# A change to a kernel

A Trainium2 kernel in raw Bass. Each change is traced through the code before it is run; then its result is given, and at the end why.

## The inputs

The reference program's inputs, by name, type and shape:

~~~text
x: float32 [64, 256, 256]
adj: int32 [64, 256, 256]
L0_gnn_W: float32 [256, 256]
L0_gnn_a: float32 [512, 1]
L0_ffn_W_in: float32 [256, 1160]
L0_ffn_conv_w: float32 [640, 4]
L0_ffn_conv_b: float32 [640]
L0_ffn_dt_bias: float32 [8]
L0_ffn_A_log: float32 [8]
L0_ffn_D: float32 [8]
L0_ffn_norm_w: float32 [512]
L0_ffn_W_out: float32 [512, 256]
L0_ffn_W_lin: float32 [256, 256]
L0_ffn_b_lin: float32 [256]
L1_gnn_adj: float32 [1]
L1_gnn_weight: float32 [4, 256, 256]
L1_gnn_bias: float32 [256]
L1_ffn_gate_w: float32 [256, 8]
L1_ffn_gate_b: float32 [8]
L1_ffn_w1: float32 [8, 256, 1024]
L1_ffn_b1: float32 [8, 1024]
L1_ffn_w2: float32 [8, 1024, 256]
L1_ffn_b2: float32 [8, 256]
~~~

## The kernel

This version passes the check below. Parts that the changes do not touch are left out, as marked.

~~~python
from contextlib import ExitStack
import concourse.bass as bass
from concourse import mybir
ALU = mybir.AluOpType
ACT = mybir.ActivationFunctionType
F32 = mybir.dt.float32
BF16 = mybir.dt.bfloat16
I32 = mybir.dt.int32
F32R = mybir.dt.float32r
AX = mybir.AxisListType
# ... lines 11 to 17 stand in the diff
        return
    eng.wait_ge(sem, n)
class Chain:
# ... lines 21 to 24 left out
    def link(self, eng, ins, b, carrier=None):
        self.n += 1
        assert self.n <= self.per
        ins.then_inc(self.sem, 1)
        eng.wait_ge(self.sem, b * self.per + self.n)
        if carrier:
            carrier(eng)
    def end(self):
        assert self.n == self.per, self.n
def graph_mamba_moe(nc, io, out):
    x_d, xt_d, adj_d, adjt_d = io["x"], io["xT"], io["adj"], io["adjT"]
    NB, N, D = x_d.shape
    T = N // P
    DK = D // P
    DIN = io["L0_ffn_W_out"].shape[0]
    H = io["L0_ffn_D"].shape[0]
    HD = DIN // H
    XB = DIN // P
    CONVC = io["L0_ffn_conv_w"].shape[0]
    TAPS = io["L0_ffn_conv_w"].shape[1]
    NS = (CONVC - DIN) // 2
    CB = CONVC // P
    R = io["L1_gnn_weight"].shape[0]
    E = io["L1_ffn_gate_w"].shape[1]
# ... lines 49 to 52 left out
    SLOTS = E * CAP
# ... lines 54 to 57 left out
    SPARE = TILES * GROUP
# ... lines 59 to 62 left out
    WUP = D // P * FF + FB
    WDN = FB * D + D
    GX = D + E
# ... lines 66 to 73 stand in the diff
        def sb(name, shape, dt=F32):
# ... lines 75 to 94 stand in the diff
        ones_row = sb("ones_row", [P, N])
        mhalf = sb("mhalf", [P, T])
        BEATS = 384
# ... lines 98 to 100 left out
        WS = GX + 2 + E
        w_gc = sb("w_gc", [P, DK, WS])
        w_in = sb("w_in", [P, DK, 2 * DIN + 2 * NS + H])
# ... lines 104 to 108 left out
        a_neg = sb("a_neg", [P, 2])
# ... lines 110 to 121 left out
        base = sb("base", [P, E])
# ... lines 123 to 130 left out
        adj = pair("adj_sb", I32, N)
        adjt = pair("adjt_sb", I32, N)
# ... lines 133 to 144 left out
        xs = sb("xs", [P, XB, N])
        zs = sb("zs", [P, XB, N])
        bT, cT = sb("bT", [NS, N]), sb("cT", [NS, N])
        dt_abs, dt_exp, dt_ln = sb("dt_abs", [P, N]), sb("dt_exp", [P, N]), sb("dt_ln", [P, N])
        dt_pos, dt, dA, cs = sb("dt_pos", [P, N]), sb("dt", [P, N]), sb("dA", [P, N]), sb("cs", [P, N])
# ... lines 150 to 156 stand in the diff
            "p (i k d) -> p i k d", i=2, k=DK)
        y, y2 = sb("y", [P, XB, N]), sb("y2", [P, XB, N])
        y2h, y2s = sb("y2h", [P, 2, N]), sb("y2s", [P, N])
        x2, x2b = pair("x2", F32, GX), pair("x2b", F32, GX)
# ... lines 161 to 167 left out
        row = sb("row", [P, T, ROW])
        lg, lg2, ge, eq, rv = (sb(n_, [P, GT, E]) for n_ in ("lg", "lg2", "ge", "eq", "rv"))
        oh = sb("oh", [P, GT, E])
        ohb = sb("ohb", [P, GT, E], BF16)
        cum, cumo, limo = (sb(n_, [P, GT, E]) for n_ in ("cum", "cumo", "limo"))
        lmax, gsum, grec, gmax, rmax, prb, slot1, lm, kept, tr1, df, kd = (
            sb(n_, [P, GT]) for n_ in
            ("lmax", "gsum", "grec", "gmax", "rmax", "prb", "slot1", "lm", "kept", "tr1", "df", "kd"))
        prk = sb("prk", [P, GT, 2])
        slot = sb("slot", [P, GT], I32)
        tid = sb("tid", [P, GT], I32)
# ... lines 179 to 211 left out
        built, rows_named, built_v, a_exp, a_ready = map(sem, ("built", "rows_named", "built_v", "a_exp", "a_ready"))
# ... lines 213 to 220 left out
        ch1, ch1b, ch2, ch3, ch4, chr_ = (Chain(sem(n_), k_) for n_, k_ in
# ... lines 222 to 231 left out
        g_made, g_ready, x_turned, xdt_ready, expo_made, decay_ready, m_ready, y_made = map(
            sem, ("g_made", "g_ready", "x_turned", "xdt_ready", "expo_made", "decay_ready",
                  "m_ready", "y_made"))
# ... lines 235 to 247 left out
        owner_ready, w_row_ready, rowi_ready, idr_in, idr_ready, ids_turned, ids_ready = map(
            sem, ("owner_ready", "w_row_ready", "rowi_ready", "idr_in", "idr_ready", "ids_turned", "ids_ready"))
# ... lines 250 to 255 stand in the diff
            return a.rearrange("(h o) -> h o", o=1)
        gb = io["L1_ffn_gate_b"].partition_broadcast(P)
# ... lines 258 to 304 left out
        def carry(eng):
            sites[0] += 1
            beat = beats[:, sites[0] % BEATS:sites[0] % BEATS + 1]
            if eng is pool_engine[0]:
                return nc.gpsimd.tensor_tensor(beat, mhalf[:, 0:1], mhalf[:, 0:1], ALU.mult)
            else:
                nc.vector.memset(beat, 0.0)
# ... lines 312 to 350 left out
        def _(sp):
# ... lines 352 to 355 left out
            def step(b1_, b2_, b3_, turn_):
# ... lines 357 to 362 left out
                if b2_ is not None:
                    need(sp, masks_ready, b2_)
                    sp.dma_start(adjt[:], adjt_v[b2_]).then_inc(adjt_in, 16)
                if b3_ is not None:
                    sp.wait_ge(x3_ready, b3_ + 1)
                    sp.dma_start(x3_v[b3_], row[:, :, 0:D]).then_inc(x3_out, 16)
                    sp.wait_ge(rstd_ready[3], b3_ + 1)
                    sp.dma_start(rows_v[b3_][:, :, 0:GX + 2], row[:, :, 0:GX + 2]).then_inc(rows_out, 16)
# ... lines 371 to 376 left out
        def _(pool):
            gp = nc.gpsimd
            pool_engine[0] = pool
            gp.memset(ones_row[:], 1.0)
            gp.memset(mhalf[:], -0.5)
            gp.memset(onesb[:], 1.0)
# ... lines 383 to 397 stand in the diff
            gp.iota(tokf[:], [[P, GT]], base=-GB * N, channel_multiplier=1, allow_small_or_imprecise_dtypes=True)
            gp.iota(tile_no[:], [[1, TILES]], base=0, channel_multiplier=0, allow_small_or_imprecise_dtypes=True)
            gp.iota(part_no[:], [[0, 1]], base=0, channel_multiplier=1, allow_small_or_imprecise_dtypes=True)
            gp.iota(steps[:], [[GROUP, TE]], base=0, channel_multiplier=0, allow_small_or_imprecise_dtypes=True)
            gp.iota(ids_init[:], [[1, (SLOTS + SPARE) // P]], base=NT,
                    channel_multiplier=(SLOTS + SPARE) // P).then_inc(built, 1)
            pool.wait_ge(built, 2)
            pool.dma_start(ids_d[0:SLOTS + SPARE, :].rearrange("(p f) o -> p (f o)", p=P), ids_init[:]).then_inc(ids_set, 16)
            def rsqrt(i, b):
                pool.wait_ge(var_ready[i], b + 1)
                gp.tensor_tensor(rstd[i][:], ve[i][:], mhalf[:], ALU.pow).then_inc(rstd_ready[i], 1)
            def place(g):
                pool.wait_ge(slot_ready, g + 1)
                carry(pool)
                for t in range(GT):
                    gp.indirect_dma_start(
                        ids_d, bass.IndirectOffsetOnAxis(slot[:, t:t + 1], 0), tid[:, t:t + 1], None,
                    ).then_inc(ids_out, 16)
            def edge_masks(first, last):
                for r in range(first, last):
                    ins = gp.tensor_scalar(masks[:, :, r, :], adjt[:], float(r + 1), None, ALU.is_equal)
                return ins
            def step(b1_, b2_, b3_, turn_):
# ... lines 421 to 436 left out
                if b1_ is not None:
# ... lines 438 to 440 left out
                    gp.tensor_scalar(noedge[:], adj[:], 0.0, NEG_BIG, ALU.is_le, ALU.mult).then_inc(noedge_ready, 1)
# ... lines 442 to 463 left out
                if b2_ is not None:
# ... lines 465 to 470 left out
                    gp.tensor_tensor(y2s[:], y2h[:, 0, :], y2h[:, 1, :], ALU.add).then_inc(y2s_ready, 1)
# ... lines 472 to 505 left out
            gp.indirect_dma_start(idr, None, ids_v, bass.IndirectOffsetOnAxis(rowi[:], 0)).then_inc(idr_in, 16)
# ... lines 507 to 517 left out
            for n in range(TILES):
                if n >= 1 and n + 1 < TILES:
                    pool.wait_ge(hid_ready, FB * n)
                    carry(pool)
                    fetch_up(n + 1)
                    pool.wait_ge(sum_ready, n)
                    carry(pool)
# ... lines 525 to 533 left out
        def _(act):
            def copy(dst, src):
                return nc.scalar.activation(dst, src, ACT.Copy)
            def tap(c, b):
                src = bank[6][:, 0:N] if c == XB else bank[3 + c // 2][:, (c % 2) * N:(c % 2 + 1) * N]
                return nc.scalar.activation(conv[:, c, :], src, ACT.Identity, bias=conv_b[:, c:c + 1],
                                            scale=conv_w[:, c, TAPS - 1:TAPS])
            act.dma_start(xT[:], xt_v[0]).then_inc(xt_in, 16)
# ... lines 542 to 547 stand in the diff
                act.wait_ge(h_made, 4 * b + i + 1)
                copy(hT[:, d, 512 * c:512 * (c + 1)], bank[6 + c][:, :]).then_inc(hT_ready, 1)
            def step(b1_, b2_, b3_, turn_):
# ... lines 551 to 554 left out
                if b2_ is not None:
                    if is_first(b2_):
                        act.wait_ge(mix_in, 16 * len(mix_loads))
                        nc.scalar.activation(a_neg[:, 0:1], a_log[:], ACT.Exp).then_inc(a_exp, 1)
                    act.wait_ge(proj_made, 5 * b2_ + 1)
                    need(act, dt_ready, b2_)
                    v = bank[6][:, N:2 * N]
                    nc.scalar.activation(dt_abs[:], v, ACT.Abs, bias=dt_b[:]).then_inc(dt_act, 1)
                    act.wait_ge(dt_act, 3 * b2_ + 1)
                    nc.scalar.activation(dt_exp[:], dt_abs[:], ACT.Exp, scale=-1.0).then_inc(dt_act, 1)
                    need(act, xs_ready, b2_)
# ... lines 566 to 572 left out
                if b3_ is not None:
                    act.wait_ge(xn2_ready, b3_ + 1)
                    need(act, h_made, 4 * b3_)
                    copy(xp[0][:], xn2[:]).then_inc(part_a, 1)
                if b2_ is not None:
                    act.wait_ge(dt_act, 3 * b2_ + 2)
                    nc.scalar.activation(dt_ln[:], dt_exp[:], ACT.Ln, bias=1.0).then_inc(dt_act, 1)
# ... lines 580 to 593 left out
                if b2_ is not None:
                    act.wait_ge(proj_made, 5 * b2_ + 4)
                    need(act, yz_ready, 2 * b2_)
# ... lines 597 to 599 left out
                if b2_ is not None:
                    act.wait_ge(conv_ready, 9 * b2_ + 3)
                    need(act, g_made, b2_)
                    nc.scalar.activation(bT[:], conv[0:NS, XB, :], ACT.Silu)
                    nc.scalar.activation(cT[:], conv[NS:P, XB, :], ACT.Silu).then_inc(bc_ready, 1)
                    act.wait_ge(conv_ready, 9 * b2_ + 9)
                    need(act, yd_ready, 2 * b2_)
                    nc.scalar.activation(xs[:], conv[:, 0:XB, :], ACT.Silu).then_inc(xs_ready, 1)
                    act.wait_ge(proj_made, 5 * b2_ + 5)
                    nc.scalar.activation(zs[:, 2:4, :], bank[2][:, :], ACT.Silu).then_inc(zs_ready, 1)
                if b1_ is not None:
                    act.wait_ge(s2_made, b1_ + 1)
                    need(act, e_ready, b1_)
                    for t in range(T):
                        ins = nc.scalar.activation(z[:, t, :], bank[7][:, 0:N], ACT.Identity, bias=s12[:, t, 0:1])
# ... lines 615 to 644 stand in the diff
                        act.wait_ge(proj_made, 5 * b2_ + 5)
                    copy(xn1T[:], bank[5][:, :]).then_inc(xn1T_ready, 1)
                if b2_ is not None:
                    need(act, y2s_ready, b2_)
# ... lines 649 to 657 left out
            def turn(n):
                for k in range(DK):
                    act.wait_ge(xg_turned, DK * n + k + 1)
                    ins = copy(xgT[:, k, :], bank[6 + k][:, 0:GROUP])
                ins.then_inc(xgT_ready, 1)
            def body(n, q, half, lap):
                act.wait_ge(up_in[q % 2], 16 * (half + 1))
                for f in range(FB):
                    act.wait_ge(up_made, FB * n + f + 1)
                    if f == 0 and not (isinstance(n, int) and n == 0):
                        need(act, down_made, TG * n)
                    nc.scalar.activation(hid(f), bank[f % 4][:, 0:GROUP], ACT.Relu,
                                         bias=b1[q % 2][:, f:f + 1]).then_inc(hid_ready, 1)
                if not (isinstance(n, int) and n == TILES - 1):
                    turn(n + 1)
            turn(0)
            tiles(act, body)
        @block.vector
        def _(dve):
            v = nc.vector
# ... lines 678 to 699 stand in the diff
                ins = v.scalar_tensor_tensor(w_gc[:, k, GX + 2:WS], bank[6][:, 0:E], -1.0 / D, gate_w[:, k, :], ALU.mult,
                                             ALU.add)
            ins.then_inc(gwc_ready, 1)
            dve.wait_ge(w_sum_made, 1)
            for k in range(DK):
                ins = v.scalar_tensor_tensor(w_gc[:, k, 0:D], bank[4][:, 0:D], -1.0 / D, w_gat[:, k, 0:D], ALU.mult,
                                             ALU.add)
# ... lines 707 to 711 left out
            carry(dve)
            for i in range(2):
                for k in range(DK):
                    v.tensor_tensor_reduce(junk[:, i, k, :], w_gc[:, k, 0:D], a_bc[:, i, :], 1.0, 0.0, ALU.mult,
                                           ALU.add, w_gc[:, k, GX + i:GX + i + 1])
            dve.wait_ge(gat_more_ready, 1)
            dve.wait_ge(more_sum_made, 1)
            for k in range(DK):
                ins = v.scalar_tensor_tensor(w_gc[:, k, D:GX], bank[4][:, D:GX], -1.0 / D, w_gat[:, k, D:GX], ALU.mult,
                                             ALU.add)
            ins.then_inc(w_gc_ready, 1)
            def deviation(i, src, chain, b):
                for t in range(T):
                    ins = v.bn_stats(stats[i][:, t, :], src[:, t, 0:D])
                chain.link(dve, ins, b, carry)
                for t in range(T):
                    ins = v.bn_aggr(mv[i][:, t, :], stats[i][:, t, :])
                chain.link(dve, ins, b)
                v.tensor_scalar(ve[i][:], mv[i][:, :, 1], EPS, None, ALU.add).then_inc(var_ready[i], 1)
            def normalise(i, dst, src, done, b):
                dve.wait_ge(rstd_ready[i], b + 1)
                for t in range(T):
                    ins = v.tensor_scalar(dst[:, t, :], src[:, t, 0:D], mv[i][:, t, 0:1], rstd[i][:, t:t + 1],
                                          ALU.subtract, ALU.mult)
                ins.then_inc(done, 1)
            def taps(blocks, b):
                first = {XB: 0, 0: 3, 2: 6}[blocks[0]]
                for k in range(1, TAPS):
                    for c in blocks:
                        src = bank[6][:, 0:N] if c == XB else bank[3 + c // 2][:, (c % 2) * N:(c % 2 + 1) * N]
                        ins = v.scalar_tensor_tensor(conv[:, c, k:N], src[:, 0:N - k], conv_w[:, c, TAPS - 1 - k:TAPS - k],
                                                     conv[:, c, k:N], ALU.mult, ALU.add)
                    ins.then_inc(conv_ready, 1)
# ... lines 745 to 753 stand in the diff
                chr_.start()
                dve.wait_ge(lg_in, GB * g + GB)
                lk(v.tensor_reduce(lmax[:], lg[:], AX.X, ALU.max))
                v.tensor_tensor(lg2[:], lg[:], three(lmax), ALU.subtract).then_inc(lg_ready, 1)
                dve.wait_ge(ge_ready, g + 1)
                v.tensor_reduce(gsum[:], ge[:], AX.X, ALU.add)
                lk(v.tensor_reduce(gmax[:], ge[:], AX.X, ALU.max))
                v.reciprocal(grec[:], gsum[:])
                lk(v.tensor_tensor(eq[:], ge[:], three(gmax), ALU.is_equal))
# ... lines 763 to 765 left out
                need(dve, cum_made, g)
                v.tensor_tensor(ohb[:], rev[:], three(rmax), ALU.is_equal).then_inc(oh_ready, 1)
                v.tensor_tensor(oh[:], rev[:], three(rmax), ALU.is_equal)
                need(dve, ids_out, 16 * GT * g)
                lk(v.tensor_scalar(tokf[:], tokf[:], float(GB * N), None, ALU.add))
                v.tensor_copy(tid[:], tokf[:])
                v.tensor_scalar(tr1[:], tokf[:], float(SLOTS + SPARE + 1), None, ALU.add)
            def counts(g):
                lk = lambda ins: chr_.link(dve, ins, g)
# ... lines 775 to 777 left out
                v.tensor_tensor(base[:], base[:], bank[7][:, GT * E:(GT + 1) * E], ALU.add).then_inc(base_ready, 1)
# ... lines 779 to 791 left out
            def remainder(b):
                dve.wait_ge(part_a, b + 1)
                v.tensor_tensor(xp[1][:], xn2[:], xp_hi, ALU.subtract).then_inc(part_v, 1)
            def step(b1_, b2_, b3_, turn_):
# ... lines 796 to 802 left out
                if b2_ is not None:
# ... lines 804 to 806 left out
                    v.tensor_scalar(dt_pos[:], bank[6][:, N:2 * N], dt_b[:], 0.0, ALU.add, ALU.max)
# ... lines 808 to 810 left out
                if b2_ is not None:
# ... lines 812 to 814 left out
                    if is_first(b2_):
                        dve.wait_ge(w_proj_made, 1)
                        for k in range(2):
# ... lines 818 to 831 stand in the diff
                    v.scalar_tensor_tensor(cs3[:], cs_m[:], less_mid[:], cs_r[:], ALU.mult,
                                           ALU.add).then_inc(cs_ready, 1)
                if b1_ is not None:
# ... lines 835 to 837 left out
                    ch1.link(dve, ins, b1_, carry)
                    dve.wait_ge(noedge_ready, b1_ + 1)
                    carry(dve)
                    for t in range(T):
                        ins = v.tensor_tensor_reduce(e[:, t, :], z[:, t, :], noedge[:, t, :], 1.0, -3e38, ALU.add,
                                                     ALU.max, emax[:, t:t + 1])
                    ch1.link(dve, ins, b1_)
# ... lines 845 to 850 left out
                if is_first(b2_):
                    dve.wait_ge(more_made, 1)
                    v.tensor_copy(w_rel[:, :, :, D:GX], bank[6][:, REL:REL + R * DK * E].rearrange(
                        "p (r k e) -> p r k e", r=R, k=DK))
# ... lines 855 to 865 stand in the diff
                if g_ is not None:
                    slots(g_)
                if b2_ is not None:
                    weigh(range(0, 2), b2_)
                if b1_ is not None:
                    dve.wait_ge(prob_ready, 2 * b1_ + 2)
                    ch1.link(dve, v.reciprocal(rsum[:], esum[:]), b1_)
# ... lines 873 to 884 left out
                    for t in range(T):
                        ins = v.scalar_tensor_tensor(x1[:, t, :], bank[t][:, 0:GX], rsum[:, t:t + 1],
                                                     x[:, t, :], ALU.mult, ALU.add)
# ... lines 888 to 894 left out
                if b2_ is not None:
                    for u in range(2):
                        dve.wait_ge(y_made, 2 * b2_ + 1 + u)
                        for j in (2 * u, 2 * u + 1):
                            ins = v.scalar_tensor_tensor(y[:, j, :], xs[:, j, :], d_col[:, j:j + 1],
                                                         bank[2 + u][:, (j % 2) * N:(j % 2 + 1) * N], ALU.mult,
                                                         ALU.add)
# ... lines 902 to 905 left out
                if b3_ is not None:
                    dve.wait_ge(gy_made, b3_ + 1)
# ... lines 908 to 914 stand in the diff
                    best_expert(g_)
                elif b3_ is not None:
                    dve.wait_ge(x3_ready, b3_ + 1)
                    deviation(3, row[:, :, 0:D], ch4, b3_)
                if b2_ is not None:
                    dve.wait_ge(out_made, b2_ + 1)
                    v.tensor_scalar(ve[4][:], bank[5][:, 0:T], 1.0 / DIN, EPS, ALU.mult, ALU.add).then_inc(var_ready[4], 1)
                if g_ is not None and b3_ is not None:
                    dve.wait_ge(x3_ready, b3_ + 1)
                    deviation(3, row[:, :, 0:D], ch4, b3_)
                if b2_ is not None:
# ... lines 926 to 928 left out
                    for t in range(T):
                        ins = v.scalar_tensor_tensor(x2[:, t, :], bank[(4, 2)[t]][:, 0:GX], rstd[4][:, t:t + 1],
                                                     x1b[:, t, :], ALU.mult, ALU.add)
# ... lines 932 to 967 left out
            v.tensor_scalar(w_row[:], owner[:], part_no[:], None, ALU.add).then_inc(w_row_ready, 1)
# ... lines 969 to 982 left out
            def body(n, q, half, lap):
# ... lines 984 to 1004 left out
                v.tensor_tensor(yo[i], yo[i], xg[q][:, :, 0:D], ALU.add).then_inc(yo_ready, 1)
# ... lines 1006 to 1008 left out
        def _(pe):
            mm, turn = nc.tensor.matmul, nc.tensor.transpose
# ... lines 1011 to 1045 left out
            def relate(t, relations):
                for r in relations:
                    for d in range(DK):
                        ins = mm(bank[6 + t][:, 0:GX], hT[:, d, r * N + t * P:r * N + (t + 1) * P],
                                 w_rel[:, r, d, :], start=r == 0 and d == 0, stop=r == R - 1 and d == DK - 1)
                return ins
            def count(g):
                pe.wait_ge(oh_ready, g + 1)
                mm(bank[7][:, 0:E], triub[:], ohb[:, 0, :], start=True, stop=True)
                mm(bank[7][:, E:(GT + 1) * E], onesb[:], ohb[:, 0:1, :].broadcast_to([P, GT, E]), start=True,
                   stop=False, skip_group_check=True)
                mm(bank[7][:, E:GT * E], triub[:], ohb[:, 1:GT, :], start=False, stop=False, skip_group_check=True)
                for j in range(1, GT):
                    ins = mm(bank[7][:, (j + 1) * E:(GT + 1) * E], onesb[:],
                             ohb[:, j:j + 1, :].broadcast_to([P, GT - j, E]), start=False, stop=j == GT - 1,
                             skip_group_check=True)
                ins.then_inc(cum_made, 1)
            def expo(heads, b):
                pe.wait_ge(cs_ready, b + 1)
                for h in heads:
                    if h == 0:
                        pe.wait_ge(zs_ready, 2 * b + 2)
                    elif h == 1:
# ... lines 1069 to 1088 stand in the diff
            def step(b1_, b2_, b3_, turn_):
                if b2_ is not None:
                    if is_first(b2_):
                        pe.wait_ge(mix_in, 16 * len(mix_loads))
                    pe.wait_ge(xn1T_ready, b2_ + 1)
                    need(pe, yd_ready, 2 * b2_)
                    if b3_ is not None:
                        need(pe, x3_ready, b3_)
                    project(bank[6][:, 0:N], DIN + DIN)
                    for k in range(DK):
                        ins = mm(bank[6][:, N:2 * N], w_dt[:, k, :], xn1T[:, k, :], start=k == 0, stop=k == DK - 1)
                    ins.then_inc(proj_made, 1)
                    for u in range(2):
                        if u == 1:
                            need(pe, x2_ready, b2_)
# ... lines 1104 to 1125 left out
                if b3_ is not None:
# ... lines 1127 to 1133 left out
                    for d in range(DK):
                        for c in range(2):
# ... lines 1136 to 1141 left out
                            for part in range(2):
                                if d == 0 and c == 0 and part == 1:
                                    pe.wait_ge(part_v, b3_ + 1)
                                for t in range(T):
                                    ins = mm(bank[6 + c][:, :], xp[part][:, t, d * P:(d + 1) * P],
# ... lines 1147 to 1153 left out
                if b1_ is not None:
# ... lines 1155 to 1157 left out
                    for t in range(T):
                        ins = mm(bank[7][:, t * P:(t + 1) * P], s12[:, t, 1:2].broadcast_to([P, P]), identf[:],
                                 start=True, stop=True)
                    ins.then_inc(s2_made, 1)
                if b3_ is not None:
                    relate(0, range(2, R))
                if b2_ is not None:
# ... lines 1165 to 1180 stand in the diff
                    for c in range(XB):
                        for k in range(DK):
                            mm(bank[6][:, PROJ + c * E:PROJ + (c + 1) * E], w_outT[:, k, c * P:(c + 1) * P],
                               w_lin[:, k, D:GX], start=k == 0, stop=k == DK - 1)
                    pe.wait_ge(rel_in, 16 * len(rel_loads))
                    for r in range(R):
                        for i in range(DK):
                            for k in range(DK):
                                j = REL + (r * DK + i) * E
# ... lines 1190 to 1195 stand in the diff
                    relate(1, range(0, 2))
                if b1_ is not None:
                    pe.wait_ge(wh_ready, b1_ + 1)
                    for t in range(T):
                        pe.wait_ge(prob_ready, 2 * b1_ + t + 1)
                        for k in range(T):
                            ins = turn(bank[0][:, k * N + t * P:k * N + (t + 1) * P], prob[:, t, k * P:(k + 1) * P],
                                       identf[:])
                    ins.then_inc(prob_turned, 1)
                if is_first(b1_):
                    pe.wait_ge(w_out_scaled, 1)
                    for k in range(DK):
                        for c in range(XB):
                            ins = turn(bank[2 + k][:, c * P:(c + 1) * P], w_out[:, c, k * P:(k + 1) * P], identf[:])
                    ins.then_inc(w_out_turned, 1)
                    for i in range(DK):
                        for k in range(DK):
                            mm(bank[6][:, (3 + i) * E:(4 + i) * E], w_linT[:, k, i * P:(i + 1) * P], gwc[:, k, :],
                               start=k == 0, stop=k == DK - 1)
                    for i in range(2):
                        for k in range(DK):
                            ins = mm(bank[6][:, (5 + i) * E:(6 + i) * E], b_cols[:, i, k:k + 1].broadcast_to([P, P]),
# ... lines 1218 to 1224 stand in the diff
                    for t in range(T):
                        for k in range(T):
                            ins = mm(bank[t][:, 0:GX], probT[:, k, t * P:(t + 1) * P], wh[:, k, :],
                                     start=k == 0, stop=k == T - 1)
                    ins.then_inc(hp_made, 1)
                if b2_ is not None:
                    expo(range(4, H), b2_)
                if b3_ is not None:
                    relate(1, range(2, 3))
                if b1_ is not None and not is_last(b1_):
# ... lines 1235 to 1241 stand in the diff
                            for i in range(2):
                                h = 2 * j + i
                                ins = mm(bank[2 + j // 2][HD * i:HD * (i + 1), (j % 2) * N + t * P:(j % 2 + 1) * N],
                                         xdt[:, t, h * HD:(h + 1) * HD], decay[:, h, first:past], start=t == 0,
                                         stop=True, skip_group_check=t == 1)
                        if j % 2:
                            ins.then_inc(y_made, 1)
# ... lines 1249 to 1253 left out
                for t in range(T):
                    if b2_ is not None:
                        for j in range(XB):
                            if t == 0 and j % 2 == 0:
                                pe.wait_ge(yz_ready, 2 * b2_ + 1 + j // 2)
                            ins = mm(bank[(4, 2)[t]][:, 0:GX], y[:, j, t * P:(t + 1) * P], w_proj[:, j, :],
# ... lines 1260 to 1322 left out
def kernel(**inputs):
# ... lines 1324 to 1342 left out
    for name, a in given.items():
        arrays[f"in_{name}"] = a
        io[name] = nc.dram_tensor(f"in_{name}", a.shape, mybir.dt.from_np(a.dtype), kind="ExternalInput").ap()
# ... lines 1346 to 1352 left out
~~~

## The check

Each version is built for the chip and then run in the instruction-level simulator with its race detector on. The run must end, and the outputs must be finite and agree with the reference within bounds. A version can fail by a data race, a semaphore race, a deadlock, NaN or inf, wrong values, a read of memory that it has not written, or a refusal by the build. The simulator fills memory that was never written with NaN and refuses most reads of bytes that still belong to an earlier tile.

## Change 1, to the kernel above

~~~diff
--- before.py
+++ after.py
@@ -11,7 +11,7 @@
 P = 128
 EPS = 1e-5
 NEG_BIG = -9000000000000000.0
-NEG_MASK = -1e30
+TINY, MASKED = 2.0 ** -120, -2.0 ** 60
 SLOPE = 0.2
 def need(eng, sem, n):
     if isinstance(n, int) and n <= 0:
@@ -66,8 +66,9 @@
     ROW = GX + 4
     assert T == 2 and DK == 2 and XB == 4 and CB == XB + 1 and H == 2 * XB and 2 * NS == P
     assert R == 4 and E == 8 and CAP % GROUP == 0 and NT % GROUP == 0 and D % P == 0 and TILES <= P and NB % GB == 0 and NB >= 3 * GB
-    EXPO = (2, 5, 3, 4)
+    EXPO = (2, 3, 4, 5)
     TRI = N + P
+    GW = TRI + T * H
     ctx = ExitStack()
     with ctx:
         ctx.enter_context(nc.allow_non_contiguous_dma(reason="a few small vectors, one value to a partition"))
@@ -75,20 +76,22 @@
             return ctx.enter_context(nc.sbuf_tensor(name, shape, dt))
         def sem(name):
             return ctx.enter_context(nc.semaphore(name))
-        bank = [ctx.enter_context(nc.psum_tensor(f"bank{i}", [P, 512], F32)) for i in range(6)]
-        bank67 = ctx.enter_context(nc.psum_tensor("bank67", [P, 2, 512], F32))
-        bank += [bank67[:, i, :] for i in range(2)]
+        banks = ctx.enter_context(nc.psum_tensor("bank", [P, 8, 512], F32))
+        bank = [banks[:, i, :] for i in range(8)]
         rows_d = nc.dram_tensor("token_rows", [NT, ROW], F32, kind="Internal").ap()
         ids_d = nc.dram_tensor("slot_ids", [SLOTS + SPARE + NT, 1], I32, kind="Internal").ap()
         identf = sb("identf", [P, P])
-        identb = sb("identb", [P, P], BF16)
         onesb = sb("onesb", [P, P], BF16)
         triub = sb("triub", [P, P], BF16)
-        negmask = sb("negmask", [P, P], BF16)
         sel = sb("sel", [P, H // 4, P], BF16)
         selneg = sb("selneg", [P, H // 4, N], BF16)
         row_no = sb("row_no", [P, 1], I32)
-        row_head, row_quad, row_part = (sb(n_, [P, 1], I32) for n_ in ("row_head", "row_quad", "row_part"))
+        row_head, row_quad, row_part, row_mark = (sb(n_, [P, 1], I32) for n_ in
+                                                  ("row_head", "row_quad", "row_part", "row_mark"))
+        mark, named, used, minus_used, spare = (sb(n_, [P, 1]) for n_ in ("mark", "named", "used", "minus_used", "spare"))
+        raise_by, mask_by, first_mark, low, again = (sb(n_, [P, 1]) for n_ in
+                                                     ("raise_by", "mask_by", "first_mark", "low", "again"))
+        factors = sb("factors", [P, N])
         head_off = sb("head_off", [P, 1])
         mine, mine_neg = sb("mine", [P, H // 4]), sb("mine_neg", [P, H // 4])
         less_hi, less_mid = sb("less_hi", [P, 1]), sb("less_mid", [P, 1])
@@ -150,7 +153,8 @@
         cs3 = sb("cs3", [P, N], BF16)
         cs_h, cs_r, cs_m = sb("cs_h", [P, N], BF16), sb("cs_r", [P, N]), sb("cs_m", [P, N], BF16)
         xdt = pair("xdt", F32, DIN)
-        g = sb("g", [P, TRI + T * H])
+        place_no, marked = dt_abs[:], dt_exp[:, 0:P]
+        g, causal = sb("g", [P, GW]), sb("causal", [P, GW])
         dtT = g[:, TRI:TRI + T * H].rearrange("p (t h) -> p t h", t=T)
         decay = sb("decay", [P, H, TRI])
         junk = decay[:, :, :].rearrange("p h n -> p (h n)")[:, 0:2 * DK * D].rearrange(
@@ -250,6 +254,7 @@
         xgn_ready, xg_turned, xgT_ready, up_made, hid_ready, down_made, sum_ready, yo_ready = map(
             sem, ("xgn_ready", "xg_turned", "xgT_ready", "up_made", "hid_ready", "down_made", "sum_ready", "yo_ready"))
         che, chp = Chain(sem("dve_expert"), 5), Chain(sem("dve_plan"), 10)
+        expo_banks = banks[:, 2:4, :], banks[:, 4:6, :]
         def by_tile(a):
             return a.rearrange("(t p) d -> p t d", p=P)
         def col(a):
@@ -383,15 +388,16 @@
             gp.memset(prk[:], 0.0)
             for a, v in ((cpos, 1e4), (cneg, -1e4), (czero, 0.0)):
                 gp.memset(a[:], v)
-            gp.memset(negmask[:], 0.0)
-            gp.memset(identb[:], 0.0)
+            gp.memset(causal[:], 1.0)
             gp.memset(identf[:], 0.0).then_inc(built, 1)
             pool.wait_ge(built, 1)
-            for a in (identf, identb):
-                gp.affine_select(a[:], a[:], [[-1, P]], ALU.not_equal, 1.0, base=0, channel_multiplier=1)
+            gp.affine_select(identf[:], identf[:], [[-1, P]], ALU.not_equal, 1.0, base=0, channel_multiplier=1)
             gp.affine_select(triub[:], onesb[:], [[1, P]], ALU.is_ge, 0.0, base=0, channel_multiplier=-1)
-            gp.affine_select(negmask[:], negmask[:], [[1, P]], ALU.is_ge, NEG_MASK, base=0, channel_multiplier=-1)
+            for first in (0, N):
+                gp.affine_select(causal[:, first:first + P], causal[:, first:first + P], [[1, P]], ALU.is_ge, 0.0, base=0,
+                                 channel_multiplier=-1)
             gp.iota(row_no[:], [[0, 1]], base=0, channel_multiplier=1)
+            gp.iota(place_no, [[0, T], [1, P]], base=0, channel_multiplier=0, allow_small_or_imprecise_dtypes=True)
             gp.iota(base[:], [[CAP, E]], base=0, channel_multiplier=0, allow_small_or_imprecise_dtypes=True)
             gp.iota(lim[:], [[0, GT], [CAP, E]], base=CAP, channel_multiplier=0, allow_small_or_imprecise_dtypes=True)
             gp.iota(rev[:], [[0, GT], [-1, E]], base=E, channel_multiplier=0, allow_small_or_imprecise_dtypes=True)
@@ -542,6 +548,12 @@
             def gate_exponents(g):
                 act.wait_ge(lg_ready, g + 1)
                 nc.scalar.activation(ge[:], lg2[:], ACT.Exp).then_inc(ge_ready, 1)
+            def exponentials(j, b):
+                act.wait_ge(expo_made, 8 * b + 2 * j + 2)
+                if j == 0:
+                    need(act, y_made, 2 * b)
+                nc.scalar.activation(decay[:, 2 * j:2 * j + 2, :], expo_banks[j % 2][:, :, 0:TRI],
+                                     ACT.Exp).then_inc(decay_ready, 1)
             def h_part(i, b):
                 d, c = i // 2, i % 2
                 need(act, gy_made, b)
@@ -615,30 +627,26 @@
                     ins.then_inc(z_ready, 1)
                     need(act, hp_made, b1_)
                     need(act, x1_ready, b1_)
-                    for t in range(T):
-                        copy(x[:, t, D:GX], bank[t][:, GX + 2:WS])
+                    copy(x[:, :, D:GX], banks[:, 0:T, GX + 2:WS])
+                    for t in range(T):
                         ins = nc.scalar.activation(wh[:, t, :], bank[t][:, 0:GX], ACT.Copy, scale=rstd[0][:, t:t + 1])
                     ins.then_inc(wh_ready, 1)
                 nc.scalar.preload_act_table(ACT.Exp)
-                if b2_ is not None:
-                    act.wait_ge(g_made, b2_ + 1)
-                    need(act, m_ready, 4 * b2_)
-                    copy(g[:], bank[5][:, 0:TRI + T * H]).then_inc(g_ready, 1)
                 if b1_ is not None:
                     act.wait_ge(e_ready, b1_ + 1)
                     need(act, prob_turned, b1_)
                     for t in range(T):
                         nc.scalar.activation(prob[:, t, :], e[:, t, :], ACT.Exp, bias=nmax[:, t:t + 1],
                                              accum_out=esum[:, t:t + 1]).then_inc(prob_ready, 1)
+                if b2_ is not None:
+                    exponentials(0, b2_)
+                if b1_ is not None:
                     act.wait_ge(prob_turned, b1_ + 1)
                     need(act, hp_made, b1_)
                     copy(probT[:], bank[0][:, :]).then_inc(probT_ready, 1)
                 if b2_ is not None:
-                    for h in range(H):
-                        act.wait_ge(expo_made, 8 * b2_ + h + 1)
-                        if h == 0:
-                            need(act, y_made, 2 * b2_)
-                        nc.scalar.activation(decay[:, h, :], bank[EXPO[h % 4]][:, 0:TRI], ACT.Exp).then_inc(decay_ready, 1)
+                    for j in range(1, H // 2):
+                        exponentials(j, b2_)
                 if b1_ is not None:
                     act.wait_ge(xn1_turned, b1_ + 1)
                     if b2_ is not None:
@@ -678,22 +686,48 @@
             dve.wait_ge(built, 2)
             v.tensor_scalar(row_head[:], row_no[:], H - 1, None, ALU.bitwise_and)
             v.tensor_scalar(row_quad[:], row_no[:], 5, None, ALU.logical_shift_right)
+            v.tensor_scalar(row_mark[:], row_no[:], 31, 2, ALU.bitwise_and, ALU.logical_shift_left)
             v.tensor_scalar(row_part[:], row_no[:], 3, 3, ALU.logical_shift_right,
                             ALU.bitwise_and).then_inc(rows_named, 1)
             dve.wait_ge(rows_named, 1)
-            v.tensor_tensor(head_off[:], row_head[:], row_quad[:], ALU.subtract)
-            v.tensor_scalar(less_hi[:], row_part[:], 1.0, -1.0, ALU.is_ge, ALU.mult)
-            v.tensor_scalar(less_mid[:], row_part[:], 2.0, -1.0, ALU.is_ge, ALU.mult).then_inc(rows_named, 1)
+            v.tensor_copy(mark[:], row_mark[:])
+            v.tensor_scalar(named[:], row_part[:], 3.0, None, ALU.is_lt)
+            v.tensor_tensor(head_off[:], row_head[:], row_quad[:], ALU.subtract).then_inc(rows_named, 1)
             dve.wait_ge(rows_named, 2)
+            carry(dve)
             for u in range(H // 4):
-                v.tensor_scalar(mine[:, u:u + 1], head_off[:], 4.0 * u, None, ALU.is_equal)
-                ins = v.tensor_scalar(mine_neg[:, u:u + 1], head_off[:], 4.0 * u, -1.0, ALU.is_equal, ALU.mult)
+                ins = v.tensor_scalar(mine[:, u:u + 1], head_off[:], 4.0 * u, named[:], ALU.is_equal, ALU.mult)
             ins.then_inc(rows_named, 1)
             dve.wait_ge(rows_named, 3)
+            v.tensor_scalar(mine_neg[:], mine[:], -1.0, None, ALU.mult)
+            v.tensor_tensor(used[:], mine[:, 0:1], mine[:, 1:2], ALU.add).then_inc(rows_named, 1)
+            dve.wait_ge(rows_named, 4)
+            v.tensor_scalar(minus_used[:], used[:], -1.0, None, ALU.mult)
+            v.tensor_scalar(spare[:], used[:], -1.0, 1.0, ALU.mult, ALU.add).then_inc(rows_named, 1)
+            dve.wait_ge(rows_named, 5)
+            carry(dve)
+            v.tensor_scalar(less_hi[:], row_part[:], 1.0, minus_used[:], ALU.is_ge, ALU.mult)
+            v.tensor_scalar(less_mid[:], row_part[:], 2.0, minus_used[:], ALU.is_ge, ALU.mult)
+            v.tensor_scalar(first_mark[:], mark[:], 0.0, spare[:], ALU.is_equal, ALU.mult)
+            v.tensor_scalar(raise_by[:], spare[:], 1.0 / TINY, None, ALU.mult)
+            v.tensor_scalar(low[:], spare[:], TINY, None, ALU.mult)
+            v.tensor_scalar(mask_by[:], spare[:], MASKED, None, ALU.mult).then_inc(rows_named, 1)
+            dve.wait_ge(rows_named, 6)
+            carry(dve)
+            v.tensor_tensor(again[:], used[:], first_mark[:], ALU.add)
+            v.tensor_scalar(marked, place_no[:, 0:P], mark[:], mask_by[:], ALU.is_lt, ALU.mult)
+            v.tensor_scalar(factors[:], place_no, mark[:], raise_by[:], ALU.is_equal, ALU.mult).then_inc(rows_named, 1)
+            dve.wait_ge(rows_named, 7)
             carry(dve)
             for u in range(H // 4):
                 v.tensor_scalar(sel[:, u, :], ones_row[:, 0:P], mine[:, u:u + 1], None, ALU.mult)
-                v.tensor_scalar(selneg[:, u, :], ones_row[:], mine_neg[:, u:u + 1], None, ALU.mult)
+                v.tensor_scalar(selneg[:, u, 0:P], marked, mine_neg[:, u:u + 1], None, ALU.add)
+                v.tensor_scalar(selneg[:, u, P:N], ones_row[:, P:N], mine_neg[:, u:u + 1], None, ALU.mult)
+            v.tensor_scalar(factors[:], factors[:], 1.0, None, ALU.max).then_inc(rows_named, 1)
+            dve.wait_ge(rows_named, 8)
+            v.tensor_tensor(factors[:, 0:1], first_mark[:], low[:], ALU.max)
+            v.tensor_scalar(factors[:, P:P + 1], again[:], TINY, None, ALU.max).then_inc(rows_named, 1)
+            dve.wait_ge(rows_named, 9)
             dve.wait_ge(gat_in, 16 * len(gat_loads))
             dve.wait_ge(gate_sum_made, 1)
             for k in range(DK):
@@ -745,9 +779,10 @@
                     dve.wait_ge(conv_ready, 9 * b + first + k)
             def weigh(pairs, b):
                 for j in pairs:
-                    dve.wait_ge(decay_ready, 8 * b + 2 * j + 2)
-                    v.tensor_tensor(decay[:, 2 * j:2 * j + 2, :], decay[:, 2 * j:2 * j + 2, :],
-                                    g[:, 0:TRI].unsqueeze(1).broadcast_to([P, 2, TRI]), ALU.mult).then_inc(m_ready, 1)
+                    dve.wait_ge(decay_ready, 4 * b + j + 1)
+                    v.scalar_tensor_tensor(decay[:, 2 * j:2 * j + 2, :], decay[:, 2 * j:2 * j + 2, :], 1.0,
+                                           g[:, 0:TRI].unsqueeze(1).broadcast_to([P, 2, TRI]), ALU.min,
+                                           ALU.mult).then_inc(m_ready, 1)
             def best_expert(g):
                 lk = lambda ins: chr_.link(dve, ins, g)
                 three = lambda a: a[:].unsqueeze(2).broadcast_to([P, GT, E])
@@ -818,14 +853,14 @@
                             ins = v.tensor_copy(w_proj[:, 2 * k:2 * k + 2, 0:D], bank[6 + k].rearrange("p (c d) -> p c d", d=D))
                         ins.then_inc(w_proj_ready, 1)
                         dve.wait_ge(a_exp, 1)
-                        v.tensor_scalar(a_neg[:, 1:2], a_neg[:, 0:1], -1.0, None, ALU.mult).then_inc(a_ready, 1)
+                        v.tensor_scalar(a_neg[:, 1:2], a_neg[:, 0:1], minus_used[:], None, ALU.mult).then_inc(a_ready, 1)
                         dve.wait_ge(a_ready, 1)
                     dve.wait_ge(dt_act, 3 * b2_ + 3)
                     ins = v.tensor_tensor(dt[:], dt_pos[:], dt_ln[:], ALU.add)
                     ins.then_inc(dt_ready, 1)
                     dve.wait_ge(dt_ready, b2_ + 1)
                     ch2.link(dve, v.tensor_scalar(dA[:], dt[:], a_neg[:, 1:2], None, ALU.mult), b2_)
-                    ch2.link(dve, v.tensor_tensor_scan(cs[:], ones_row[:], dA[:], 0.0, ALU.mult, ALU.add), b2_)
+                    ch2.link(dve, v.tensor_tensor_scan(cs[:], factors[:], dA[:], 1.0, ALU.mult, ALU.add), b2_)
                     ch2.link(dve, v.tensor_copy(cs_h[:], cs[:]), b2_)
                     ch2.link(dve, v.scalar_tensor_tensor(cs_r[:], cs_h[:], less_hi[:], cs[:], ALU.mult, ALU.add), b2_)
                     ch2.link(dve, v.tensor_copy(cs_m[:], cs_r[:]), b2_)
@@ -855,11 +890,13 @@
                     v.tensor_copy(w_proj[:, :, D:GX], bank[6][:, PROJ:PROJ + XB * E].rearrange(
                         "p (c e) -> p c e", c=XB)).then_inc(more_ready, 1)
                 if b2_ is not None:
+                    dve.wait_ge(g_made, b2_ + 1)
+                    v.tensor_tensor(g[:], bank[3][:, 0:GW], causal[:], ALU.mult).then_inc(g_ready, 1)
                     dve.wait_ge(g_ready, b2_ + 1)
                     for t in range(T):
                         dve.wait_ge(x_turned, 2 * b2_ + t + 1)
                         ins = v.tensor_tensor(xdt[:, t, :].rearrange("p (h c) -> p h c", h=H),
-                                              bank[3 + t][:, :].rearrange("p (h c) -> p h c", h=H),
+                                              bank[4 + t][:, :].rearrange("p (h c) -> p h c", h=H),
                                               dtT[:, t, :].unsqueeze(2).broadcast_to([P, H, HD]), ALU.mult)
                         ins.then_inc(xdt_ready, 1)
                 g_ = to_slot(turn_)
@@ -908,7 +945,7 @@
                     dve.wait_ge(x2b_ready, b3_ + 1)
                     need(dve, x3_out, 16 * b3_)
                     need(dve, rows_out, 16 * b3_)
-                    ins = v.tensor_tensor(row[:, :, 0:GX], bank67[:, :, 0:GX], x2b[:], ALU.add)
+                    ins = v.tensor_tensor(row[:, :, 0:GX], banks[:, 6:8, 0:GX], x2b[:], ALU.add)
                     ins.then_inc(x3_ready, 1)
                 g_ = to_route(turn_)
                 if g_ is not None:
@@ -1069,20 +1106,20 @@
                         pe.wait_ge(g_ready, b + 1)
                     elif h in (2, 3):
                         pe.wait_ge(xdt_ready, 2 * b + h - 1)
-                    else:
-                        pe.wait_ge(decay_ready, 8 * b + h - 3)
-                    mm(bank[EXPO[h % 4]][:, :].rearrange("p (s l) -> p s l", s=T)[:, :, 0:P], identb[:],
-                       negmask[:].unsqueeze(1).broadcast_to([P, T, P]), start=True, stop=True)
+                    elif h % 2 == 0:
+                        pe.wait_ge(decay_ready, 4 * b + h // 2 - 1)
+                    q, u = h % 4, h // 4
+                    mm(bank[EXPO[q]][:, 0:N], sel[32 * q:32 * q + 32, u, :], cs3[32 * q:32 * q + 32, :],
+                       start=True, stop=False, skip_group_check=True)
+                for h in heads:
+                    q, u = h % 4, h // 4
+                    mm(bank[EXPO[q]][:, N:TRI], sel[32 * q:32 * q + 32, u, :], cs3[32 * q:32 * q + 32, P:N],
+                       start=False, stop=False, skip_group_check=True)
                 for first, width, s, l in ((0, N, 0, 0), (N, TRI - N, P, P)):
                     for h in heads:
                         q, u = h % 4, h // 4
-                        mm(bank[EXPO[q]][:, first:first + width], sel[32 * q:32 * q + 3 * H, u, :],
-                           cs3[32 * q:32 * q + 3 * H, l:N], start=False, stop=False, skip_group_check=True)
-                for first, width, s, l in ((0, N, 0, 0), (N, TRI - N, P, P)):
-                    for h in heads:
-                        q, u = h % 4, h // 4
-                        ins = mm(bank[EXPO[q]][:, first:first + width], cs3[32 * q:32 * q + 3 * H, s:s + P],
-                                 selneg[32 * q:32 * q + 3 * H, u, 0:width], start=False, stop=True,
+                        ins = mm(bank[EXPO[q]][:, first:first + width], cs3[32 * q:32 * q + 32, s:s + P],
+                                 selneg[32 * q:32 * q + 32, u, 0:width], start=False, stop=True,
                                  skip_group_check=True)
                         if s:
                             ins.then_inc(expo_made, 1)
@@ -1165,16 +1202,16 @@
                     pe.wait_ge(dt_ready, b2_ + 1)
                     pe.wait_ge(zs_ready, 2 * b2_ + 1)
                     pe.wait_ge(bc_ready, b2_ + 1)
-                    mm(bank[5][:, 0:N], bT[:, 0:P], cT[:], start=True, stop=True)
-                    mm(bank[5][:, N:TRI], bT[:, P:N], cT[:, P:N], start=True, stop=True)
-                    for t in range(T):
-                        ins = turn(bank[5][:, TRI + t * H:TRI + (t + 1) * H], dt[0:H, t * P:(t + 1) * P],
+                    mm(bank[3][:, 0:N], bT[:, 0:P], cT[:], start=True, stop=True)
+                    mm(bank[3][:, N:TRI], bT[:, P:N], cT[:, P:N], start=True, stop=True)
+                    for t in range(T):
+                        ins = turn(bank[3][:, TRI + t * H:TRI + (t + 1) * H], dt[0:H, t * P:(t + 1) * P],
                                    identf[0:H, 0:H])
                     ins.then_inc(g_made, 1)
                     pe.wait_ge(xs_ready, b2_ + 1)
                     for t in range(T):
                         for c in range(XB):
-                            ins = turn(bank[3 + t][:, c * P:(c + 1) * P], xs[:, c, t * P:(t + 1) * P], identf[:])
+                            ins = turn(bank[4 + t][:, c * P:(c + 1) * P], xs[:, c, t * P:(t + 1) * P], identf[:])
                         ins.then_inc(x_turned, 1)
                 if is_first(b2_):
                     pe.wait_ge(lin_more_ready, 1)
@@ -1190,6 +1227,8 @@
                                 ins = mm(bank[6][:, j:j + E], w_relT[:, r, k, i * P:(i + 1) * P], gwc[:, k, :],
                                          start=k == 0, stop=k == DK - 1)
                     ins.then_inc(more_made, 1)
+                if b2_ is not None:
+                    expo(range(0, 2), b2_)
                 if b3_ is not None:
                     if b1_ is not None:
                         pe.wait_ge(z_ready, b1_ + 1)
@@ -1218,7 +1257,7 @@
                                      gwc[:, k, :], start=k == 0, stop=k == DK - 1)
                     ins.then_inc(lin_more_made, 1)
                 if b2_ is not None:
-                    expo(range(0, 4), b2_)
+                    expo(range(2, 4), b2_)
                 if b1_ is not None:
                     pe.wait_ge(probT_ready, b1_ + 1)
                     pe.wait_ge(wh_ready, b1_ + 1)
@@ -1235,7 +1274,7 @@
                     attend(0, b1_ + 1)
                     attend(1, b1_ + 1).then_inc(wh_made, 1)
                 if b2_ is not None:
-                    pe.wait_ge(decay_ready, 8 * b2_ + 8)
+                    pe.wait_ge(decay_ready, 4 * b2_ + 4)
                     for j in range(XB):
                         pe.wait_ge(m_ready, 4 * b2_ + j + 1)
                         for t, first, past in ((0, 0, N), (1, N, TRI)):
~~~

### Trace

1. Hunks in order.
   - Constants: `NEG_MASK` goes, `TINY, MASKED` come.
   - `EXPO` becomes (2,3,4,5); `GW` = 384+16 = 400.
   - PSUM: one `banks` [P,8,512] with views.
   - `identb`, `negmask` go; `row_mark`, nine [P,1] columns and `factors` come.
   - `place_no`/`marked` alias `dt_abs`/`dt_exp`; `causal` [P,400] is new.
   - `expo_banks` views banks 2-3 and 4-5.
   - Pool: `causal` and `place_no` are built.
   - ACT: `exponentials` handles two heads per instruction (`decay_ready` 4 per batch, was 8); the gate copy into `x` is merged; the `g` copy leaves ACT.
   - DVE setup: `rows_named` runs to 9.
   - `weigh` gains a min; `a_neg` uses `minus_used`; the scan uses `factors` with start 1.0.
   - DVE makes `g` from bank 3; x transposes go to banks 4, 5.
   - PE: `expo` loses the mask matmul and uses 32 rows; its calls become 0:2, 2:4, 4:H.

2. PSUM size. 8 x 512 x 4 bytes is 16 KiB per partition, exactly PSUM. Each `bank[i]` is one 2 KiB bank, and 400 columns fit in one. `banks[:, 6:8, 0:GX]` equals the old `bank67` slice.

3. Pool setup. `causal` is memset before `identf`'s `.then_inc(built, 1)`, and the selects follow `pool.wait_ge(built, 1)`. They zero l < s in columns 0:128 and 256:384; columns 128:256 and the dt columns stay 1. `place_no` is written before the iota that raises `built` to 2, and DVE waits for 2. The pattern [[0,2],[1,128]] has 256 elements, as `dt_abs` has per partition.

4. Alias lifetime. ACT overwrites `dt_abs` after `proj_made` 1 of batch 0. That needs `xn1T_ready`, hence a DVE normalise issued after the setup. The last reads of `place_no` and `marked` are signalled by `rows_named` 7 and 8 and waited on by DVE itself. No overlap remains.

5. `rows_named` count. Increments sit on `row_part` (1), `head_off` (2), the last `mine` (3), `used` (4), `spare` (5), `mask_by` (6), `factors` (7), max (8), `factors[:, P:P + 1]` (9). Each consumer waits for its producer's value: `named` as a scalar after 2, `mine_neg` by 4, `minus_used` after 5, `marked` after 7. All increments come from DVE in queue order.

6. Do used rows keep the old cumulative sum? In quadrant 0 heads 0 and 4 are used in parts 0 to 2: rows 0, 4, 8, 12, 16, 20. There spare = 0, so `raise_by`, `low`, `first_mark` are 0. `factors[:, 0:1]` = 0, so step 0 gives 0*1 + dA. All other factors are 1, and column 128 is max(1, TINY) = 1. The sum is unchanged.

7. Spare rows, row 5 (mark 20): `a_neg` is -0, so dA is zero if dt is finite. Column 0 has factor TINY, state 2^-120; at 20 the factor 2^120 gives 1; at 128 TINY; at 148 it is 1 again. Mark 0 (row 0 of a quadrant where it is spare) has 1 at columns 0 and 128. `less_hi` and `less_mid` are zero there, so `cs3` holds the step, exact in bf16. The passing code already computes dt over all 128 rows; the loads of `a_log` and `dt_b` are left out.

8. The mask by numbers. `selneg` on row m is -2^60 for l < mark, and `cs3` is 1 for s >= mark, so a pair with l < mark <= s gets -2^60 and exp 0. Row 5 at s < 20 adds only -2^-60. Are all l < s pairs masked? No: a used row leaves a gap of two marks, 8 positions, so up to seven steps give a positive exponent. `ALU.min` with 1.0 bounds that, and `causal` has made `g` zero there. An exponent past fp32 range over seven steps would write inf into `decay`; the input range is not printed, but seven decay steps make that unlikely.

9. PE accumulation. Head h writes 0:256 with start=True, clearing the bank's bits; 256:384 follows with start=False onto clear bits and overwrites. Then both regions accumulate. The Trainium skill says first_mm clears the whole 2 KiB bank in the quadrants written, so no stale term enters. Each bank receives a single row tile q from `expo`, so different row tiles do not share a bank there. A 32-row operand at 96 ends at 128.

10. Does g in bank 3 overwrite conv projections still being read? PE waits on `dt_ready`, `zs_ready`, `bc_ready`; `bc_ready` covers only conv count 9b+3, and blocks 0, 1 reach 9b+6, so that alone is insufficient. The DVE tap calls are left out, but their place is bounded. ACT waits conv 9b+9 before xs, then produces z later; DVE consumes z in its b1 block. Taps after that consumption would block both engines in the passing code, and the printed run from the dt sum to `cs_ready` has none. So the taps precede the dt sum in DVE's queue. The Trainium skill calls VectorE strict FIFO, so `dt_ready` covers the last bank 3 read. ACT's own tap must precede DVE's accumulation into the same `conv`.

11. x into banks 4, 5: `xs_ready` covers the bank 4 taps, and `zs_ready` 2b+1 keeps the guard that bank 5 had for the old g.

12. `expo` waits. h=0, bank 2: `zs_ready` 2b+2. h=1, bank 3: `g_ready`, after DVE has read it. h=2, 3, banks 4, 5: `xdt_ready` 2b+1, 2b+2. h=4: `decay_ready` 4b+1 frees banks 2-3 for 4 and 5; h=6: 4b+2 frees 4-5. `exponentials(j)` waits `expo_made` 8b+2j+2: 8b+2, 8b+4, 8b+6, 8b+8, matching head order. y waits 4b+4 before reusing banks 2, 3.

13. Removed ACT `g` copy: its `need(act, m_ready, 4 * b2_)` guarded weigh's reads. Writer and readers are now both DVE; its wait on `y_made` of the previous batch, which PE raises only after waiting for `m_ready`, orders the new write after those reads, and `dve.wait_ge(g_ready, b2_ + 1)` precedes use. `decay` overwrite is held by `need(act, y_made, 2 * b)`.

14. Could the earlier `expo(0:2)` close a cycle? It needs `g_ready`. DVE gets there after z and noedge, whose PE input `s2_made` is issued earlier, and `more_made` also precedes it. ACT then does prob (needs `e_ready`, before g on DVE), exponentials(0), probT. PE turns prob after `expo(0:2)`, then `expo(2:4)`; ACT's j=1 follows probT; DVE's weigh 0, 1 follows xdt. `expo(4:H)` needs 4b+1 and 4b+2, both available. No cycle in the printed lines. `w_out_turned` uses banks 2, 3 for the first b1, whose DVE consumer is left out; that batch has no earlier b2.

15. Operands: the two-pointer `tensor_scalar` calls use F32 scalars alike; `scalar_tensor_tensor` reads SBUF only; g's product has one PSUM input, inside VectorE's limit. SBUF grows by roughly 2.5 KiB; the total cannot be formed.

16. Weighing. The riskiest new access is g into bank 3 before `xs_ready`; `pe.wait_ge(dt_ready, b2_ + 1)` with DVE order closes it. Remaining doubt is in left-out lines that might use old `decay_ready` counts or removed names, and in the unseen SBUF total. The forecast is a pass.

Verdict before the run: it passes the check (chance of passing: 79 in 100).

### Result

The version passed the check. It also gave the right result on a Trainium2 chip.

## Why change 1 passed

A near version produced NaN or inf:

~~~text
NonfiniteError: dt.float32@bank_set+1024:[[4096, 128], [512, 2], [1, 384]]_acted has 11584 nonfinite elements, 11.783854166666668%
~~~

From that version to this one:

~~~diff
--- before.py
+++ after.py
@@ -1115,5 +1115,5 @@
                     q, u = h % 4, h // 4
                     mm(bank[EXPO[q]][:, N:TRI], sel[32 * q:32 * q + 32, u, :], cs3[32 * q:32 * q + 32, P:N],
-                       start=True, stop=False, skip_group_check=True)
+                       start=False, stop=False, skip_group_check=True)
                 for first, width, s, l in ((0, N, 0, 0), (N, TRI - N, P, P)):
                     for h in heads:
~~~

The exponents rest on the accumulate flags in `expo`. For each head, columns `0:N` take `start=True`. Columns `N:TRI` of the same bank take `start=False, stop=False`, and the negative terms are then added to both regions.

The deciding rule comes from the Trainium skill's PSUM page. A first_mm matmul clears the written-bits of its whole 2 KiB bank in the quadrants it writes, not only of its own columns. A matmul without it overwrites where the bit is clear and adds where it is set. One `start=True` per bank is therefore enough: `N:TRI` finds clear bits and overwrites.

In the near version the `N:TRI` matmul also had `start=True`. It cleared the bits over `0:N`, where the cumulative sums, entered with a plus sign, already stood, so the later `cs3` by `selneg` matmul overwrote them. The exponent there became the negated sum and the mask term alone. With a negative running sum it is positive and grows with s, so Exp overflows where it is past fp32 range and the mask does not reach.

The message fits. Offset 1024 is 2 × 512, bank 2, and [512, 2], [1, 384] is `expo_banks[0]` as `exponentials` reads it. 11584 of 128 × 2 × 384 = 98304 values are nonfinite, 11.78%. `ALU.min` in `weigh` comes too late for a check on the activation result.

The trace in hindsight. The forecast was right. Step 9 decided it: one clear per bank, then overwrite and accumulate, which is the line the near version broke. Step 16 nevertheless named the write of g into bank 3 as the riskiest access.

Step 1 is false: "nine [P,1] columns"; the two lists hold five names each, ten. On step 15's "roughly 2.5 KiB": unpadded, `factors` 1024, `causal` 1600, ten columns 40 and `row_mark` 4 make 2668, less 512 for `identb` and `negmask`, so 2156 bytes, about 2.1 KiB before any padding.

Step 10 inferred the place of left-out tap calls, and step 11 relied on the left-out ACT line that first raises `zs_ready`; the PE wait on it is printed. The passes settle the space total, the old names and the tested input range of step 8.

To carry over. When one PSUM bank holds two column regions whose accumulations are open at once, check that only the first matmul issued in that bank and quadrant has the start flag, because a second start clears the first region's written-bits and its next matmul overwrites the partial sum.
